# Scratch output of the rank counts: two alternating buffers, a separate tie region, and a wait between rank steps

A Trainium2 kernel in raw Bass, reviewed for correctness before it was run.

## The reference

~~~python
import numpy as np
import jax
import jax.numpy as jnp
def _softmax(x, axis=-1):
    return jax.nn.softmax(x, axis=axis)
def _gelu(x):
    return jax.nn.gelu(x, approximate=True)
def _silu(x):
    return jax.nn.silu(x)
def _sigmoid(x):
    return jax.nn.sigmoid(x)
def _layernorm(x, axis=-1, eps=1e-05):
    m = jnp.mean(x, axis=axis, keepdims=True)
    v = jnp.var(x, axis=axis, keepdims=True)
    return (x - m) / jnp.sqrt(v + eps)
def _scatter_add(tgt, idx, src, axis=0):
    return tgt.at[idx].add(src)
def _segment_sum(src, seg, n):
    return jax.ops.segment_sum(src, seg, n)
kernel_name = 'mk_adj_ffn_d1_adj_r2_0653f6'
def setup_inputs(seed: int=0):
    np.random.seed(seed)
    _w = jnp.asarray
    def _rec_inputs():
        import jax
        import jax.numpy as jnp
        _gk = jax.random.key(seed)
        x = 7.22e-05 + 1 * jax.random.normal(jax.random.fold_in(_gk, 1), (8, 1024, 128), jnp.float32)
        _w = (1.0 + jnp.arange(1024, dtype=jnp.float32)) ** (-0.5)
        _w = _w / _w.mean()
        _pij = jnp.clip(0.0078125 * _w[:, None] * _w[None, :], 0.0, 1.0)
        _a = jax.random.uniform(jax.random.fold_in(_gk, 2), (8, 1024, 1024)) < _pij
        _a = jnp.logical_or(_a, jnp.swapaxes(_a, -1, -2))
        _a = jnp.logical_or(_a, jnp.eye(1024, dtype=bool))
        _af = _a.astype(jnp.float32)
        adj = _af
        return (x, adj)
    x, adj = _rec_inputs()
    def _L0_gnn_setup():
        import jax, jax.numpy as jnp
        import numpy as np
        from jax import lax
        DIM = 128
        EPS = 1e-05
        def _bn(h, g, b, m, v):
            scale = g / jnp.sqrt(v + EPS)
            return h * scale[None, :, None] + (b - m * scale)[None, :, None]
        def _conv1d(h, w, pad):
            return lax.conv_general_dilated(h, w, window_strides=(1,), padding=[(pad, pad)], dimension_numbers=('NCH', 'OIH', 'NCH'))
        key = jax.random.key(seed)
        ks = jax.random.split(key, 16)
        bs, n, d = (16, 1024, DIM)
        s = 0.05
        return {'x': jax.random.normal(ks[0], (bs, n, d), jnp.float32), 'mask': jnp.ones((bs, n, n), jnp.float32), 'w_se': jax.random.normal(ks[1], (3, d), jnp.float32) * s, 'b_se': jnp.zeros((3,), jnp.float32), 'conv1_w': jax.random.normal(ks[2], (d, d, 1), jnp.float32) * s, 'bn1_g': jnp.ones((d,), jnp.float32), 'bn1_b': jnp.zeros((d,), jnp.float32), 'bn1_m': jnp.zeros((d,), jnp.float32), 'bn1_v': jnp.ones((d,), jnp.float32), 'conv2_w': jax.random.normal(ks[3], (d, d, 17), jnp.float32) * s, 'bn2_g': jnp.ones((d,), jnp.float32), 'bn2_b': jnp.zeros((d,), jnp.float32), 'bn2_m': jnp.zeros((d,), jnp.float32), 'bn2_v': jnp.ones((d,), jnp.float32), 'w_msg': jax.random.normal(ks[4], (d, d), jnp.float32) * s, 'b_msg': jnp.zeros((d,), jnp.float32), 'w_ih': jax.random.normal(ks[5], (3 * d, 2 * d), jnp.float32) * s, 'b_ih': jnp.zeros((3 * d,), jnp.float32), 'w_hh': jax.random.normal(ks[6], (3 * d, d), jnp.float32) * s, 'b_hh': jnp.zeros((3 * d,), jnp.float32)}
    _L0_gnn_all = _L0_gnn_setup()
    _L0_gnn_in = {k: v for k, v in _L0_gnn_all.items() if k in ('w_se', 'b_se', 'conv1_w', 'bn1_g', 'bn1_b', 'bn1_m', 'bn1_v', 'conv2_w', 'bn2_g', 'bn2_b', 'bn2_m', 'bn2_v', 'w_msg', 'b_msg', 'w_ih', 'b_ih', 'w_hh', 'b_hh')}
    del _L0_gnn_all
    def _L0_ffn_setup():
        import jax, jax.numpy as jnp
        import numpy as np
        B, S, D = (8, 2048, 128)
        H = 4 * D
        CAPACITY = 0.5
        key = jax.random.key(seed)
        ks = jax.random.split(key, 6)
        x = jax.random.normal(ks[0], (B, S, D), dtype=jnp.float32)
        attention_mask = jnp.zeros((B, 1, 1, S), dtype=jnp.float32)
        wr = jax.random.normal(ks[1], (D, 1), dtype=jnp.float32) * 0.02
        br = jnp.zeros((1,), dtype=jnp.float32)
        w1 = jax.random.normal(ks[2], (D, H), dtype=jnp.float32) * 0.02
        b1 = jnp.zeros((H,), dtype=jnp.float32)
        w2 = jax.random.normal(ks[3], (H, D), dtype=jnp.float32) * 0.02
        b2 = jnp.zeros((D,), dtype=jnp.float32)
        return {'x': x, 'attention_mask': attention_mask, 'wr': wr, 'br': br, 'w1': w1, 'b1': b1, 'w2': w2, 'b2': b2}
    _L0_ffn_all = _L0_ffn_setup()
    _L0_ffn_in = {k: v for k, v in _L0_ffn_all.items() if k in ('attention_mask', 'wr', 'br', 'w1', 'b1', 'w2', 'b2')}
    del _L0_ffn_all
    return {'x': x, 'adj': adj, 'L0_gnn_w_se': _L0_gnn_in['w_se'], 'L0_gnn_b_se': _L0_gnn_in['b_se'], 'L0_gnn_conv1_w': _L0_gnn_in['conv1_w'], 'L0_gnn_bn1_g': _L0_gnn_in['bn1_g'], 'L0_gnn_bn1_b': _L0_gnn_in['bn1_b'], 'L0_gnn_bn1_m': _L0_gnn_in['bn1_m'], 'L0_gnn_bn1_v': _L0_gnn_in['bn1_v'], 'L0_gnn_conv2_w': _L0_gnn_in['conv2_w'], 'L0_gnn_bn2_g': _L0_gnn_in['bn2_g'], 'L0_gnn_bn2_b': _L0_gnn_in['bn2_b'], 'L0_gnn_bn2_m': _L0_gnn_in['bn2_m'], 'L0_gnn_bn2_v': _L0_gnn_in['bn2_v'], 'L0_gnn_w_msg': _L0_gnn_in['w_msg'], 'L0_gnn_b_msg': _L0_gnn_in['b_msg'], 'L0_gnn_w_ih': _L0_gnn_in['w_ih'], 'L0_gnn_b_ih': _L0_gnn_in['b_ih'], 'L0_gnn_w_hh': _L0_gnn_in['w_hh'], 'L0_gnn_b_hh': _L0_gnn_in['b_hh'], 'L0_ffn_attention_mask': _L0_ffn_in['attention_mask'], 'L0_ffn_wr': _L0_ffn_in['wr'], 'L0_ffn_br': _L0_ffn_in['br'], 'L0_ffn_w1': _L0_ffn_in['w1'], 'L0_ffn_b1': _L0_ffn_in['b1'], 'L0_ffn_w2': _L0_ffn_in['w2'], 'L0_ffn_b2': _L0_ffn_in['b2']}
def reference(x, adj, L0_gnn_w_se, L0_gnn_b_se, L0_gnn_conv1_w, L0_gnn_bn1_g, L0_gnn_bn1_b, L0_gnn_bn1_m, L0_gnn_bn1_v, L0_gnn_conv2_w, L0_gnn_bn2_g, L0_gnn_bn2_b, L0_gnn_bn2_m, L0_gnn_bn2_v, L0_gnn_w_msg, L0_gnn_b_msg, L0_gnn_w_ih, L0_gnn_b_ih, L0_gnn_w_hh, L0_gnn_b_hh, L0_ffn_attention_mask, L0_ffn_wr, L0_ffn_br, L0_ffn_w1, L0_ffn_b1, L0_ffn_w2, L0_ffn_b2):
    import jax
    import jax.numpy as jnp
    def _L0_gnn_ref(x, mask, w_se, b_se, conv1_w, bn1_g, bn1_b, bn1_m, bn1_v, conv2_w, bn2_g, bn2_b, bn2_m, bn2_v, w_msg, b_msg, w_ih, b_ih, w_hh, b_hh):
        import jax, jax.numpy as jnp
        import numpy as np
        from jax import lax
        DIM = 128
        EPS = 1e-05
        def _bn(h, g, b, m, v):
            scale = g / jnp.sqrt(v + EPS)
            return h * scale[None, :, None] + (b - m * scale)[None, :, None]
        def _conv1d(h, w, pad):
            return lax.conv_general_dilated(h, w, window_strides=(1,), padding=[(pad, pad)], dimension_numbers=('NCH', 'OIH', 'NCH'))
        d = x.shape[-1]
        xc = jnp.transpose(x, (0, 2, 1))
        h = _bn(_conv1d(xc, conv1_w, 0), bn1_g, bn1_b, bn1_m, bn1_v)
        h = jax.nn.relu(h)
        h = _bn(_conv1d(h, conv2_w, 8), bn2_g, bn2_b, bn2_m, bn2_v)
        x_conv = jnp.transpose(jax.nn.relu(h + xc), (0, 2, 1))
        s = x @ w_se.T + b_se
        sq = jnp.sum(s * s, axis=-1)
        dist = sq[:, :, None] + sq[:, None, :] - 2.0 * jnp.einsum('bnd,bmd->bnm', s, s)
        A = jnp.exp(-dist) * mask
        msg = jax.nn.relu(x @ w_msg.T + b_msg)
        x_nmp = jnp.einsum('bnm,bmd->bnd', A, msg)
        x_in = jnp.concatenate([x_conv, x_nmp], axis=-1)
        gi = x_in @ w_ih.T + b_ih
        gh = x @ w_hh.T + b_hh
        gi_r, gi_z, gi_n = (gi[..., :d], gi[..., d:2 * d], gi[..., 2 * d:])
        gh_r, gh_z, gh_n = (gh[..., :d], gh[..., d:2 * d], gh[..., 2 * d:])
        r = jax.nn.sigmoid(gi_r + gh_r)
        z = jax.nn.sigmoid(gi_z + gh_z)
        nn_ = jnp.tanh(gi_n + r * gh_n)
        return (1.0 - z) * nn_ + z * x
    def _L0_ffn_ref(x, attention_mask, wr, br, w1, b1, w2, b2):
        import jax, jax.numpy as jnp
        import numpy as np
        B, S, D = (8, 2048, 128)
        H = 4 * D
        CAPACITY = 0.5
        b, s, d = x.shape
        weights = (jnp.einsum('bsd,do->bso', x, wr) + br)[..., 0]
        k = max(1, int(CAPACITY * s))
        kk = k - 1 if k > 1 else 1
        _, idx = jax.lax.top_k(weights, k)
        sel_idx = idx[:, :kk]
        sel = jnp.take_along_axis(x, sel_idx[:, :, None], axis=1)
        h = jax.nn.gelu(jnp.einsum('bkd,dh->bkh', sel, w1) + b1)
        y = jnp.einsum('bkh,hd->bkd', h, w2) + b2
        w_sel = jnp.take_along_axis(weights, sel_idx, axis=1)
        y = y * w_sel[..., None]
        batch_idx = jnp.arange(b)[:, None]
        processed = jnp.zeros_like(x).at[batch_idx, sel_idx].set(y)
        return processed + x
    x = x + _L0_gnn_ref(_layernorm(x, axis=-1), adj, L0_gnn_w_se, L0_gnn_b_se, L0_gnn_conv1_w, L0_gnn_bn1_g, L0_gnn_bn1_b, L0_gnn_bn1_m, L0_gnn_bn1_v, L0_gnn_conv2_w, L0_gnn_bn2_g, L0_gnn_bn2_b, L0_gnn_bn2_m, L0_gnn_bn2_v, L0_gnn_w_msg, L0_gnn_b_msg, L0_gnn_w_ih, L0_gnn_b_ih, L0_gnn_w_hh, L0_gnn_b_hh)
    x = x + _L0_ffn_ref(_layernorm(x, axis=-1), L0_ffn_attention_mask, L0_ffn_wr, L0_ffn_br, L0_ffn_w1, L0_ffn_b1, L0_ffn_w2, L0_ffn_b2)
    return x
_drawn_inputs = setup_inputs
def setup_inputs(seed=0):
    import zlib
    import numpy as np
    out = dict(_drawn_inputs(seed))
    spreads = {'L0_gnn_b_se': (0.0, 0.8),
     'L0_gnn_bn1_g': (1.0, 0.6),
     'L0_gnn_bn1_b': (0.0, 0.489),
     'L0_gnn_bn1_m': (0.0, 0.44),
     'L0_gnn_bn1_v': (1.0, 0.6),
     'L0_gnn_bn2_g': (1.0, 0.6),
     'L0_gnn_bn2_b': (0.0, 0.751),
     'L0_gnn_bn2_m': (0.0, 0.687),
     'L0_gnn_bn2_v': (1.0, 0.6),
     'L0_gnn_b_msg': (0.0, 0.1),
     'L0_gnn_b_ih': (0.0, 0.278),
     'L0_gnn_b_hh': (0.0, 0.388),
     'L0_ffn_b1': (0.0, 0.8),
     'L0_ffn_b2': (0.0, 0.8)}
    factors = {'L0_ffn_wr': 8.0, 'L0_ffn_w1': 8.0, 'L0_ffn_w2': 8.0}
    for name, (base, spread) in spreads.items():
        noise = np.random.default_rng([zlib.crc32(name.encode()), seed]).standard_normal(out[name].shape)
        drawn = base * np.exp(spread * noise) if base else spread * noise
        out[name] = jnp.asarray(drawn.astype(out[name].dtype))
    for name, factor in factors.items():
        out[name] = (out[name] * factor).astype(out[name].dtype)
    return out
~~~

## The kernel before

This version failed with a data race:

~~~text
RaceCondition: Single-core race (core 0)
WRITE(junk) without proper synchronization with prior op WRITE(junk) which is DVE instruction #191, but this WRITE is only synchronized with DVE instructions through #188.
Prior Instruction I-2156 : DVE TensorScalarPtr wait:S[W_ok]>=2 out=[dt.bfloat16@junk_set:[[1024, 128], [1, 1024]], dt.float32@acc_set+8:[[24, 128], [1, 1]]] in=[dt.float32@W_set:[[1024, 128], [1, 1024]], dt.float32@R_set+256:[[4128, 128], [1, 1]]] op0=AluOpType.is_gt reverse0=False op1=AluOpType.add reverse1=False apply_transpose=False is_tensor_scalar_addr=False is_scalar_tensor_tensor=False is_tensor_tensor_scan=False negate_second_output=False 
Current Instruction I-2157 : DVE TensorScalarPtr out=[dt.bfloat16@junk_set:[[1024, 128], [1, 128]], dt.float32@acc_set+16:[[24, 128], [1, 1]]] in=[dt.float32@W_set:[[1024, 128], [1, 128]], dt.float32@R_set+256:[[4128, 128], [1, 1]], dt.float32@cst_set+128:[[262, 128], [1, 128]]] op0=AluOpType.is_equal reverse0=False op1=AluOpType.mult reverse1=False apply_transpose=False is_tensor_scalar_addr=False is_scalar_tensor_tensor=True is_tensor_tensor_scan=False negate_second_output=False  update:S[rank_ok]++1
~~~

Parts that the change does not touch are left out, as marked.

~~~python
from contextlib import ExitStack
import numpy as np
import concourse.bass as bass
from concourse import mybir
F32 = mybir.dt.float32
F32R = mybir.dt.float32r
BF16 = mybir.dt.bfloat16
U32, I32 = mybir.dt.uint32, mybir.dt.int32
ALU = mybir.AluOpType
ACT = mybir.ActivationFunctionType
P = 128
B = 8
N = 1024
T = N // P
D = 128
HALF = 512
NH = N // HALF
TH = HALF // P
K2 = 17
PAD = K2 // 2
HID = 4 * D
HT = HID // D
NU = T * NH
S = 3
EPS = 1e-5
KEEP = N // 2 - 1
NE, NA = 2, 4
NX = 4
ROW = 2 * D + 2
R_W, R_AT = 2 * D, 2 * D + 1
NXS = 3
LAG = 3
W_AT = 11
EARLY = {11: 0, 13: 1, 15: 2}
C_ID, C_TRI, C_MASK = 0, P, 2 * P
U_HI, U_LO, U_ONE, V_HI, V_LO, V_ONE = range(6)
N_CONST = 2 * P + 6
def constants():
    c = np.zeros((P, N_CONST), np.float32)
    c[:, C_ID:C_ID + P] = np.eye(P)
    c[:, C_TRI:C_TRI + P] = np.tril(np.ones((P, P)), -1)
    m = c[:, C_MASK:]
    for j in range(2):
        for i in range(S):
            r = S * j + i
            m[0 + r, U_HI] = 1
            m[32 + r, U_LO] = 1
            for q in (0, 32):
                m[q + r, V_HI if j == 0 else V_LO] = -2
            m[64 + r, U_HI if j == 0 else U_LO] = 1
            m[64 + r, V_ONE] = 1
            m[96 + r, U_ONE] = 1
            m[96 + r, V_HI if j == 0 else V_LO] = 1
    return c
(V_G1, V_B1, V_M1, V_V1, V_G2, V_B2, V_M2, V_V2) = range(8)
V_BIH, V_BHH, V_F1, V_F2, V_BR, V_BSE, V_MSG = 8, 11, 14, 18, 19, 20, 21
V_WR = V_MSG + D
N_LOADED = V_WR + D
V_SC1, V_SC2, V_SH1, V_SH2, V_T1, V_T2, V_GB, V_NHB, V_EXP = (
    N_LOADED + k for k in (0, 1, 2, 3, 4, 5, 6, 8, 9))
N_VEC = V_EXP + T
W_C1, W_SE, W_MSG, W_IH = 0, D, 2 * D, 3 * D
W_HH, W_F1 = W_IH + 6 * D, W_IH + 9 * D
W_F2 = W_F1 + HID
N_W = W_F2 + HID
def rows_of_embedding(a):
    r = np.zeros((P,) + a.shape[1:], a.dtype)
    for q in range(4):
        for j in range(2):
            r[32 * q + S * j:32 * q + S * (j + 1)] = a
    return r
def lay_out(i):
    g = {k.split("_", 1)[1]: np.asarray(v) for k, v in i.items() if k.startswith("L0_")}
    vecs = [g["gnn_bn1_g"], g["gnn_bn1_b"], g["gnn_bn1_m"], g["gnn_bn1_v"],
            g["gnn_bn2_g"], g["gnn_bn2_b"], g["gnn_bn2_m"], g["gnn_bn2_v"],
            *g["gnn_b_ih"].reshape(3, D), *g["gnn_b_hh"].reshape(3, D),
            *g["ffn_b1"].reshape(HT, D), g["ffn_b2"], np.repeat(g["ffn_br"], P),
            rows_of_embedding(g["gnn_b_se"])]
    vec = np.concatenate([np.stack(vecs, 1), np.tile(g["gnn_b_msg"], (P, 1)),
                          np.tile(g["ffn_wr"].T, (P, 1))], 1)
    ih = g["gnn_w_ih"].reshape(3, D, 2, D).transpose(3, 0, 2, 1).reshape(D, 6 * D)
    hh = g["gnn_w_hh"].reshape(3, D, D).transpose(2, 0, 1).reshape(D, 3 * D)
    f2 = g["ffn_w2"].reshape(HT, P, D).transpose(1, 0, 2).reshape(P, HT * D)
    wall = np.concatenate([g["gnn_conv1_w"][:, :, 0].T, rows_of_embedding(g["gnn_w_se"]).T,
                           g["gnn_w_msg"].T, ih, hh, g["ffn_w1"], f2], 1)
    conv2 = g["gnn_conv2_w"].transpose(1, 2, 0).reshape(D, K2 * D)
    return vec, wall, conv2
def build(nc, x, adj, vectors, weights, conv2_w, const, out):
    ctx = ExitStack()
    with ctx:
        def sb(name, shape, dt=F32):
            return ctx.enter_context(nc.sbuf_tensor(name, shape, dt))
        def bank(name):
            return ctx.enter_context(nc.psum_tensor(name, [P, HALF], F32))
        def sem(name):
            return ctx.enter_context(nc.semaphore(name))
        def f32(ap):
            return ap.bitcast(F32)
        cst = sb("cst", [P, N_CONST])
        ident = cst[:, C_ID:C_ID + P]
        tril = cst[:, C_TRI:C_TRI + P]
        def mask(k):
            return cst[:, C_MASK + k:C_MASK + k + 1]
        vec = sb("vec", [P, N_VEC])
        def col(k, n=1):
            return vec[:, k:k + n]
        bmsg = col(V_MSG, D)
        wr = col(V_WR, D)
        wall = sb("wall", [P, 2, N_W], F32R)
        wc2 = sb("wc2", [P, 2, K2 * D], F32R)
        def weight(at):
            return lambda k: wall[:, k, at:at + D]
        xall = sb("xall", [P, NX, T, D])
        adjb = sb("adjb", [P, T, N])
        xn = sb("xn", [P, T, D])
        st = sb("st", [P, T, 6])
        msum, mdif, vsum, mean = (sb(n, [P, T]) for n in ("msum", "mdif", "vsum", "mean"))
        ve = sb("ve", [P, T])
        rstd = sb("rstd", [P, T])
        ve2 = sb("ve2", [P, T])
        mean2, rstd2 = sb("mean2", [P, B, T]), sb("rstd2", [P, B, T])
        xT = sb("xT", [P, 2, N])
        xTH = sb("xTH", [P, 2, N], F32R)
        xTL = sb("xTL", [P, 2, N], F32R)
        wk = sb("wk", [P, N])
        hH = sb("hH", [P, N + 2 * PAD], F32R)
        hL = sb("hL", [P, N + 2 * PAD], F32R)
        sH = sb("sH", [P, N], F32R)
        sL = sb("sL", [P, N], F32R)
        U = sb("U", [P, N], F32R)
        V = sb("V", [P, N], F32R)
        xcH = sb("xcH", [P, N], F32R)
        xcL = sb("xcL", [P, N], F32R)
        nmH, nmL = sH, sL
        msgF = sb("msgF", [P, T, D])
        tr = sb("tr", [P, NH, HALF])
        tz = sb("tz", [P, NH, HALF])
        ga = sb("ga", [P, NH, HALF])
        gn = sb("gn", [P, NH, HALF])
        E = tr
        A = [tz[:, 0, :], tz[:, 1, :], ga[:, 0, :], ga[:, 1, :]]
        flat = adjb[:, :, :].rearrange("p t n -> p (t n)")
        raw_w, raw_c2 = flat[:, 0:N_W], flat[:, N_W:N_W + K2 * D]
        g = flat[:, 0:2 * HT * HALF].rearrange("p (q j n) -> p q j n", q=2, j=HT)
        o = 2 * HT * HALF
        Xs = flat[:, o:o + NXS * TH * ROW].rearrange("p (s c r) -> p s c r", s=NXS, c=TH)
        Y = wk[:, :].rearrange("p (q n) -> p q n", q=2)
        O = xn[:, :, :].rearrange("p (q c) d -> p q c d", q=2)
        gH = [[t[:, half_] for t in (a, c) for half_ in (slice(0, HALF), slice(HALF, N))]
              for a, c in ((U, V), (xcH, xcL))]
        gL = [[t[:, half_] for t in (a, c) for half_ in (slice(0, HALF), slice(HALF, N))]
              for a, c in ((hH, hL), (sH, sL))]
        R = sb("R", [P, 2, T, ROW])
        W = sb("W", [P, N])
        junk = sb("junk", [P, N], BF16)
        acc = sb("acc", [P, 3, T])
        wv = sb("wv", [P, T])
        ridx = sb("ridx", [P, 2, T], U32)
        sel = [nc.dram_tensor(f"sel{b}", (HALF, ROW), F32).ap() for b in range(B)]
        N_PARAM = 9
        D0, D1 = bank("D0"), bank("D1")
        M0, M1 = bank("M0"), bank("M1")
        N0, N1 = bank("N0"), bank("N1")
        C0, C1 = bank("C0"), bank("C1")
        Db, Mb, Nb, Cb = (D0, D1), (M0, M1), (N0, N1), (C0, C1)
        w_in, c2_in, cst_in = sem("w_in"), sem("c2_in"), sem("cst_in")
        vec_in = sem("vec_in")
        x_in = [sem("x_in0"), sem("x_in1")]
        x0_in = sem("x0_in")
        adj_in = sem("adj_in")
        prep_pool, prep_dve = sem("prep_pool"), sem("prep_dve")
        wH_ok, wL_ok = sem("wH_ok"), sem("wL_ok")
        stats1, rstd_ok, xn_ok = sem("stats1"), sem("rstd_ok"), sem("xn_ok")
        mom1, mom2, agg = sem("mom1"), sem("mom2"), sem("agg")
        xT_ps, xT_ok, xTH_ok, xTL_ok = sem("xT_ps"), sem("xT_ok"), sem("xTH_ok"), sem("xTL_ok")
        c1_ps, h_ok, hH_ok, hL_ok = sem("c1_ps"), sem("h_ok"), sem("hH_ok"), sem("hL_ok")
        s_ps, s_ok, sH_ok, sL_ok = sem("s_ps"), sem("s_ok"), sem("sH_ok"), sem("sL_ok")
        UV0_ok, UV_ok = sem("UV0_ok"), sem("UV_ok")
        m_ps, mb_ok, msg_ok, c2_ok = sem("m_ps"), sem("mb_ok"), sem("msg_ok"), sem("c2_ok")
        st2, mo21, mo22, agg2, rstd2_ok = (sem("st2"), sem("mo21"), sem("mo22"), sem("agg2"),
                                           sem("rstd2_ok"))
        c2_ps, pre_ok, xcH_ok, xcL_ok = sem("c2_ps"), sem("pre_ok"), sem("xcH_ok"), sem("xcL_ok")
        d_ps, exp_ok, k_ps, A_ok, nm_ps = (sem("d_ps"), sem("exp_ok"), sem("k_ps"), sem("A_ok"),
                                           sem("nm_ps"))
        nmH_ok, nmL_ok = sem("nmH_ok"), sem("nmL_ok")
        gate_ps = sem("gate_ps")
        tr_ok, tz_ok, ga_ok, gn_ok = sem("tr_ok"), sem("tz_ok"), sem("ga_ok"), sem("gn_ok")
        q1_ok, q2_ok, d_ok, e_ok, o_ok = (sem("q1_ok"), sem("q2_ok"), sem("d_ok"), sem("e_ok"),
                                          sem("o_ok"))
        back_ps, x1_ok = sem("back_ps"), sem("x1_ok")
        xn2_ok, base_ok, row_id, prod_ok, dot_ok, w_ok = (
            sem("xn2_ok"), sem("base_ok"), sem("row_id"), sem("prod_ok"), sem("dot_ok"), sem("w_ok"))
        wt_ps, W_ok, rank_ok, sum_ok, ridx_ok = (sem("wt_ps"), sem("W_ok"), sem("rank_ok"),
                                                 sem("sum_ok"), sem("ridx_ok"))
        sel_out = [sem("sel_out0"), sem("sel_out1")]
        base_out = [sem("base_out0"), sem("base_out1")]
        sel_in = [sem(f"sel_in{k}") for k in range(NXS)]
        t_ps, xsH_ok, xsL_ok = sem("t_ps"), sem("xsH_ok"), sem("xsL_ok")
        f1_ps, g_ok, gH_ok, gL_ok = sem("f1_ps"), sem("g_ok"), sem("gH_ok"), sem("gL_ok")
        y_ps, y_ok, yb_ps, O_ok = sem("y_ps"), sem("y_ok"), sem("yb_ps"), sem("O_ok")
        out_done = [sem("out_done0"), sem("out_done1")]
        def wait(eng, s, b, per, k):
            v = b * per + k
            if not isinstance(v, int) or v > 0:
                eng.wait_ge(s, v)
        block = ctx.enter_context(nc.Block())
        def over_batches(eng, step):
            for b in range(B):
                step(b, b % 2, b == 0, b == B - 1)
        def tile(h, k):
            return slice(h * HALF + k * P, h * HALF + (k + 1) * P)
        def half(h):
            return slice(h * HALF, (h + 1) * HALF)
        x_v = x.rearrange("b (t p) d -> b p t d", p=P)
        adj_v = adj.rearrange("b (t p) m -> b p t m", p=P)
        out_v = out.rearrange("b (t p) d -> b p t d", p=P)
        out_rows = out.rearrange("b n d -> (b n) d")
        def scattered(q, b):
            wait_sel, wait_base = 16 * T * (b // 2), 16 * (b // 2)
            return (sel_out[q], wait_sel), (base_out[q], wait_base)
        PIECES = [(raw_w[:, 0:W_IH], wall[:, :, 0:W_IH]), (raw_c2, wc2[:, :, :]),
                  (raw_w[:, W_IH:], wall[:, :, W_IH:])]
        @block.sync
        def _(sp):
            def load_x(b):
                if b > 1:
                    sp.wait_ge(x_in[b % 2], 16 * (b // 2))
                sp.dma_start(xall[:, b % NX, :, :], x_v[b]).then_inc(x_in[b % 2], 16)
            def load_adj(b):
                if b == 0:
                    sp.wait_ge(wL_ok, len(PIECES))
                else:
                    sp.wait_ge(k_ps, NU * b)
                sp.dma_start(adjb[:, :, :], adj_v[b]).then_inc(adj_in, 16)
            def store_base(b):
                sp.wait_ge(base_ok, b + 1)
                if b > 1:
                    sp.wait_ge(base_out[b % 2], 16 * (b // 2))
                sp.dma_start(out_v[b], R[:, b % 2, :, D:2 * D]).then_inc(base_out[b % 2], 16)
            def load_sel(b):
                sp.wait_ge(sel_out[b % 2], 16 * T * (b // 2 + 1))
                if b >= NXS:
                    o_ = b - NXS
                    sp.wait_ge(out_done[o_ % 2], 16 * TH * (o_ // 2 + 1))
                sp.dma_start(Xs[:, b % NXS, :, :], sel[b].rearrange("(c p) r -> p c r", p=P)).then_inc(
                    sel_in[b % NXS], 16)
            for h, landed in ((0, x0_in), (1, x_in[0])):
                hs = slice(h * TH, (h + 1) * TH)
                sp.dma_start(xall[:, 0, hs, :], x_v[0][:, hs]).then_inc(landed, 16)
            sp.dma_start(cst[:, :], const).then_inc(cst_in, 16)
            sp.dma_start(vec[:, 0:N_LOADED], vectors).then_inc(vec_in, 16)
            sp.dma_start(raw_w, weights).then_inc(w_in, 16)
            sp.dma_start(raw_c2, conv2_w).then_inc(c2_in, 16)
            load_x(1)
            load_adj(0)
            for b in range(2, NX):
                load_x(b)
            for b in range(B):
                if b > 0:
                    store_base(b - 1)
                    if b + NX - 1 < B:
                        load_x(b + NX - 1)
                if b < B - 1:
                    load_adj(b + 1)
            sp.wait_ge(k_ps, NU * B)
            for b in range(NXS):
                load_sel(b)
            store_base(B - 1)
            for b in range(NXS, B):
                load_sel(b)
            for q in range(2):
                sp.wait_ge(base_out[q], 16 * (B // 2))
                sp.wait_ge(out_done[q], 16 * TH * (B // 2))
        @block.gpsimd
        def _(pool):
            nc.gpsimd.memset(col(V_EXP, T), -0.5).then_inc(prep_pool, 1)
            pool.wait_ge(prep_pool, 1)
            def inv_std(b):
                wait(pool, agg, b, 1, 1)
                nc.gpsimd.tensor_tensor(rstd[:, :], ve[:, :], col(V_EXP, T), ALU.pow).then_inc(rstd_ok, 1)
            def inv_std2(b):
                wait(pool, agg2, b, 1, 1)
                nc.gpsimd.tensor_tensor(rstd2[:, b, :], ve2[:, :], col(V_EXP, T), ALU.pow).then_inc(rstd2_ok, 1)
            inv_std(0)
            pool.wait_ge(vec_in, 16)
            for n, (vv, tt) in enumerate(((V_V1, V_T1), (V_V2, V_T2))):
                nc.gpsimd.tensor_scalar(col(tt), col(vv), EPS, None, ALU.add).then_inc(prep_pool, 1)
                pool.wait_ge(prep_pool, 2 + 2 * n)
                nc.gpsimd.tensor_tensor(col(tt), col(tt), col(V_EXP), ALU.pow).then_inc(prep_pool, 1)
            def row_numbers(b, q):
                for s_, v in scattered(q, b):
                    if v > 0:
                        pool.wait_ge(s_, v)
                nc.gpsimd.iota(R[:, q, :, R_AT:R_AT + 1].bitcast(I32), [[P, T], [1, 1]], base=b * N,
                               channel_multiplier=1).then_inc(row_id, 1)
            def base_rows(b, q):
                pool.wait_ge(xn2_ok, b + 1)
                nc.gpsimd.tensor_tensor(R[:, q, :, D:2 * D], xall[:, b % NX, :, :], R[:, q, :, 0:D],
                                        ALU.add).then_inc(base_ok, 1)
            def rows_by_rank(b, q):
                pool.wait_ge(ridx_ok, b + 1)
# ... lines 302 to 304 left out
                for t in range(T):
                    nc.gpsimd.indirect_dma_start(
                        sel[b], bass.IndirectOffsetOnAxis(ap=ridx[:, q, t:t + 1], axis=0),
                        R[:, q, t, :], None, bounds_check=HALF - 1,
                        oob_is_err=False).then_inc(sel_out[q], 16)
            def rows_home(b, p):
                pool.wait_ge(base_out[p], 16 * (b // 2 + 1))
                for c in range(TH):
# ... lines 313 to 315 left out
                    nc.gpsimd.indirect_dma_start(
                        out_rows, bass.IndirectOffsetOnAxis(ap=at, axis=0), O[0:n, p, c, :], None,
                        bounds_check=B * N - 1, oob_is_err=False).then_inc(out_done[p], 16)
            def step(b, q, first, last):
# ... lines 320 to 488 left out
        def _(dve):
            TS, TT, STT = nc.vector.tensor_scalar, nc.vector.tensor_tensor, nc.vector.scalar_tensor_tensor
            def moments(b, mean, ve, stats, mom1, mom2, agg):
# ... lines 492 to 496 left out
                wait(dve, stats, b, T, T)
                TT(msum[:, :], me, mo, ALU.add)
                TT(mdif[:, :], me, mo, ALU.subtract)
                TS(vsum[:, :], ve_, 1.0 / D, EPS, ALU.mult, ALU.add).then_inc(mom1, 1)
                wait(dve, mom1, b, 1, 1)
                TS(mean, msum[:, :], 0.5, None, ALU.mult)
                STT(mdif[:, :], mdif[:, :], 0.25, mdif[:, :], ALU.mult, ALU.mult)
                STT(vsum[:, :], vo, 1.0 / D, vsum[:, :], ALU.mult, ALU.add).then_inc(mom2, 1)
                wait(dve, mom2, b, 1, 1)
                TT(ve, vsum[:, :], mdif[:, :], ALU.add).then_inc(agg, 1)
            def moments1(b):
                moments(b, mean[:, :], ve[:, :], stats1, mom1, mom2, agg)
            def moments2(b):
                wait(dve, x1_ok, b, NH, NH)
                moments(b, mean2[:, b, :], ve2[:, :], st2, mo21, mo22, agg2)
            def normalise(b):
                wait(dve, rstd_ok, b, 1, 1)
                for t in range(T):
                    i = TS(xn[:, t, :], xall[:, b % NX, t, :], mean[:, t:t + 1], rstd[:, t:t + 1],
                           ALU.subtract, ALU.mult)
                    if t % TH == TH - 1:
                        i.then_inc(xn_ok, 1)
            moments1(0)
            normalise(0)
            dve.wait_ge(vec_in, 16)
            dve.wait_ge(prep_pool, 5)
            n_dve = 0
            def small(ins, chained=True):
                nonlocal n_dve
                ins.then_inc(prep_dve, 1)
                n_dve += 1
                if chained:
                    dve.wait_ge(prep_dve, n_dve)
            small(TT(col(V_SC1), col(V_G1), col(V_T1), ALU.mult), False)
            small(TT(col(V_SC2), col(V_G2), col(V_T2), ALU.mult))
            small(TT(col(V_T1), col(V_M1), col(V_SC1), ALU.mult), False)
            small(TT(col(V_T2), col(V_M2), col(V_SC2), ALU.mult))
            small(TT(col(V_SH1), col(V_B1), col(V_T1), ALU.subtract), False)
            small(TT(col(V_SH2), col(V_B2), col(V_T2), ALU.subtract), False)
            small(TT(col(V_GB, 2), col(V_BIH, 2), col(V_BHH, 2), ALU.add))
            small(TS(col(V_GB, 2), col(V_GB, 2), 0.5, None, ALU.mult), False)
            small(TS(col(V_NHB), col(V_BHH + 2), 0.5, None, ALU.mult), False)
            assert n_dve == N_PARAM
            def lo_of_weights(n):
                raw, dst = PIECES[n]
                dve.wait_ge(wH_ok, n + 1)
                TT(dst[:, 1], raw, f32(dst[:, 0]), ALU.subtract).then_inc(wL_ok, 1)
            lo_of_weights(0)
            def zero_pads():
                for hb in (hH, hL):
                    nc.vector.memset(f32(hb[:, 0:PAD]), 0.0)
                    i = nc.vector.memset(f32(hb[:, PAD + N:]), 0.0)
                i.then_inc(prep_dve, 1)
            zero_pads()
            def lo_of_xT(b, q):
                for h in range(NH):
                    wait(dve, xT_ok, b, NH, h + 1)
                    wait(dve, xTH_ok, b, NH, h + 1)
                    TT(xTL[:, q, half(h)], xT[:, q, half(h)], f32(xTH[:, q, half(h)]),
                       ALU.subtract).then_inc(xTL_ok, 1)
            def lo_of_h(b):
                for h in range(NH):
                    hs = slice(PAD + h * HALF, PAD + (h + 1) * HALF)
                    wait(dve, h_ok, b, NH, h + 1)
                    wait(dve, hH_ok, b, NH, h + 1)
                    TT(hL[:, hs], wk[:, half(h)], f32(hH[:, hs]), ALU.subtract).then_inc(hL_ok, 1)
            def new_gate(b, h):
                ni = D0 if h == 0 else N0
                wait(dve, tr_ok, b, NH, h + 1)
                STT(ga[:, h, :], tr[:, h, :], 1.0, ga[:, h, :], ALU.add, ALU.mult).then_inc(q1_ok, 1)
                wait(dve, q1_ok, b, NH, h + 1)
                wait(dve, gate_ps, b, 8, 4 * h + 4)
                TT(ga[:, h, :], ga[:, h, :], ni[:, :], ALU.add).then_inc(q2_ok, 1)
            def blend(b, h, q):
                wait(dve, gn_ok, b, NH, h + 1)
                TT(ga[:, h, :], xT[:, q, half(h)], gn[:, h, :], ALU.subtract).then_inc(d_ok, 1)
                wait(dve, d_ok, b, NH, h + 1)
                wait(dve, tz_ok, b, NH, h + 1)
                STT(ga[:, h, :], tz[:, h, :], 1.0, ga[:, h, :], ALU.add, ALU.mult).then_inc(e_ok, 1)
                wait(dve, e_ok, b, NH, h + 1)
                STT(gn[:, h, :], ga[:, h, :], 0.5, gn[:, h, :], ALU.mult, ALU.add).then_inc(o_ok, 1)
            def add_msg_bias(b):
                for h in range(NH):
                    wait(dve, m_ps, b, NH, h + 1)
                    if h == 0:
                        wait(dve, nm_ps, b - 1, NU, NU)
                    TT(msgF[:, h * TH:(h + 1) * TH, :], Db[h][:, :].rearrange("p (t d) -> p t d", t=TH),
                       bmsg.unsqueeze(1).broadcast_to([P, TH, D]), ALU.add).then_inc(mb_ok, 1)
            def distance_operands(b):
                for h in range(NH):
                    hs = half(h)
                    wait(dve, sH_ok, b, NH, h + 1)
                    TT(sL[:, hs], wk[:, hs], f32(sH[:, hs]), ALU.subtract).then_inc(sL_ok, 1)
                for h in range(NH):
                    hs = half(h)
                    wait(dve, sL_ok, b, NH, h + 1)
                    wait(dve, UV0_ok, b, 2 * NH, 2 * h + 2)
                    STT(U[:, hs], f32(sL[:, hs]), mask(U_LO), f32(U[:, hs]), ALU.mult, ALU.add).then_inc(UV_ok, 1)
                    STT(V[:, hs], f32(sL[:, hs]), mask(V_LO), f32(V[:, hs]), ALU.mult, ALU.add).then_inc(UV_ok, 1)
            def state_to_nodes(b, bank_):
                for h in range(NH):
                    wait(dve, back_ps, b, NH, h + 1)
                    xs = xall[:, b % NX, h * TH:(h + 1) * TH, :]
                    TT(xs, xs, bank_[h][:, :].rearrange("p (t d) -> p t d", t=TH), ALU.add).then_inc(x1_ok, 1)
            def conv_pre(b, h, q):
                hs = half(h)
                wait(dve, c2_ok, b, NH, h + 1)
                TT(wk[:, hs], wk[:, hs], xT[:, q, hs], ALU.add).then_inc(pre_ok, 1)
            def conv_lo(b, h):
                hs = half(h)
                wait(dve, xcH_ok, b, NH, h + 1)
                STT(xcL[:, hs], wk[:, hs], 0.0, f32(xcH[:, hs]), ALU.max, ALU.subtract).then_inc(xcL_ok, 1)
            def weigh(b, u):
                wait(dve, exp_ok, b, NU, u + 1)
                wait(dve, k_ps, b, NU, u + 1)
                wait(dve, nm_ps, b, NU, u + 1 - NA)
                TT(A[u % NA], E[:, u % NE, :], Mb[u % NH][:, :], ALU.mult).then_inc(A_ok, 1)
            def lo_of_nmp(b):
                for h in range(NH):
                    wait(dve, nmH_ok, b, NH, h + 1)
                    TT(nmL[:, half(h)], Nb[h][:, :], f32(nmH[:, half(h)]), ALU.subtract).then_inc(nmL_ok, 1)
            def normalise2(b, q, ts):
                if ts[0] == 0:
                    wait(dve, rstd2_ok, b, 1, 1)
                    wait(dve, x1_ok, b, NH, NH)
                    for s_, v in scattered(q, b):
                        if v > 0:
                            dve.wait_ge(s_, v)
                for t in ts:
                    i = TS(R[:, q, t, 0:D], xall[:, b % NX, t, :], mean2[:, b, t:t + 1],
                           rstd2[:, b, t:t + 1], ALU.subtract, ALU.mult)
                if ts[-1] == T - 1:
                    i.then_inc(xn2_ok, 1)
            def products(b, q, h):
                wait(dve, xn2_ok, b, 1, 1)
                ts = slice(h * TH, (h + 1) * TH)
                TT(W[:, half(h)].rearrange("p (t d) -> p t d", t=TH), R[:, q, ts, 0:D],
                   wr.unsqueeze(1).broadcast_to([P, TH, D]), ALU.mult).then_inc(prod_ok, 1)
            def node_weights(b, q):
                wait(dve, prod_ok, b, NH, NH)
                nc.vector.tensor_reduce(wv[:, :], W[:, :].rearrange("p (t d) -> p t d", t=T), mybir.AxisListType.X,
                                        ALU.add).then_inc(dot_ok, 1)
                wait(dve, dot_ok, b, 1, 1)
                TS(R[:, q, :, R_W], wv[:, :], col(V_BR), None, ALU.add).then_inc(w_ok, 1)
            def rank(b, q, t):
                w = R[:, q, t, R_W:R_W + 1]
                if t == 0:
                    wait(dve, W_ok, b, NH, NH)
                    wait(dve, ridx_ok, b - 1, 1, 1)
                else:
                    TS(junk[:, 0:t * P], W[:, 0:t * P], w, None, ALU.is_ge, ALU.add,
                       accum_out=acc[:, 0, t:t + 1])
                TS(junk[:, t * P:], W[:, t * P:], w, None, ALU.is_gt, ALU.add, accum_out=acc[:, 1, t:t + 1])
                i = STT(junk[:, t * P:(t + 1) * P], W[:, t * P:(t + 1) * P], w, tril, ALU.is_equal, ALU.mult,
                        accum_out=acc[:, 2, t:t + 1])
                i.then_inc(rank_ok, 1)
            def indices(b, q):
                wait(dve, rank_ok, b, T, T)
                TT(acc[:, 1, :], acc[:, 1, :], acc[:, 2, :], ALU.add).then_inc(sum_ok, 1)
                wait(dve, sum_ok, b, 1, 1)
                if b > 1:
                    dve.wait_ge(sel_out[q], 16 * T * (b // 2))
                TT(ridx[:, q, :], acc[:, 0, :], acc[:, 1, :], ALU.add).then_inc(ridx_ok, 1)
            lo_of_xT(0, 0)
            lo_of_weights(1)
            def step(b, q, first, last):
                lo_of_h(b)
                if not first:
                    new_gate(b - 1, 1)
                add_msg_bias(b)
                if first:
                    lo_of_weights(2)
                else:
                    blend(b - 1, 1, 1 - q)
                distance_operands(b)
                if b > 1:
                    for t in (5, 6, 7):
                        rank(b - 2, q, t)
                    indices(b - 2, q)
                if not last:
                    dve.wait_ge(x_in[1 - q], (b + q) * 8 + 16)
                    moments1(b + 1)
                if not first:
                    state_to_nodes(b - 1, Nb)
                if not last:
                    normalise(b + 1)
                if not first:
                    moments2(b - 1)
                conv_pre(b, 0, q)
                for u in range(NU):
                    weigh(b, u)
                    if u == 4:
                        conv_lo(b, 0)
                    if u == 6:
                        conv_pre(b, 1, q)
                    if u == 9:
                        conv_lo(b, 1)
                    if not first:
                        if u < 4:
                            normalise2(b - 1, 1 - q, (2 * u, 2 * u + 1))
                        if u == 5:
                            products(b - 1, 1 - q, 0)
                        if u == 7:
                            products(b - 1, 1 - q, 1)
                        if u == 8:
                            node_weights(b - 1, 1 - q)
                        if u == NU - 1:
                            rank(b - 1, 1 - q, 0)
                lo_of_nmp(b)
                if not last:
                    lo_of_xT(b + 1, 1 - q)
                if not first:
                    rank(b - 1, 1 - q, 1)
                    rank(b - 1, 1 - q, 2)
                new_gate(b, 0)
                if not first:
                    rank(b - 1, 1 - q, 3)
                blend(b, 0, q)
                if not first:
                    rank(b - 1, 1 - q, 4)
            over_batches(dve, step)
            def lo_of_sel(b, p):
                wait(dve, xsH_ok, b, 1, 1)
                TT(xTL[:, 0, half(p)], Db[p][:, :], f32(xTH[:, 0, half(p)]), ALU.subtract).then_inc(xsL_ok, 1)
            def lo_of_gelu(b, p, j):
                wait(dve, gH_ok, b, HT, j + 1)
                wait(dve, y_ps, b - 2, 1, 1)
                TT(gL[p][j], g[:, p, j, :], f32(gH[p][j]), ALU.subtract).then_inc(gL_ok, 1)
            def updated_rows(b, p):
                wait(dve, yb_ps, b, 1, 1)
                if b > 1:
                    dve.wait_ge(out_done[p], 16 * TH * (b // 2))
                for c in range(TH):
                    xs = Xs[:, b % NXS, c, :]
                    STT(O[:, p, c, :], M0[:, c * P:(c + 1) * P], xs[:, R_W:R_W + 1], xs[:, D:2 * D], ALU.mult,
                        ALU.add).then_inc(O_ok, 1)
            def last_routing(k):
                if k == 0:
                    state_to_nodes(B - 1, (M1, N1))
                if k == 1:
                    moments2(B - 1)
                if k == 2:
                    rank(B - 2, 0, 5)
                    rank(B - 2, 0, 6)
                if k == 3:
                    rank(B - 2, 0, 7)
                    indices(B - 2, 0)
                if k == 4:
                    normalise2(B - 1, 1, tuple(range(T)))
                if k == 5:
                    products(B - 1, 1, 0)
                    products(B - 1, 1, 1)
                    node_weights(B - 1, 1)
                if 10 <= k < 10 + T:
                    rank(B - 1, 1, k - 10)
                if k == 10 + T:
                    indices(B - 1, 1)
            def ffn_step(b, q, first, last):
                if first:
                    new_gate(B - 1, 1)
                    lo_of_sel(0, 0)
                    blend(B - 1, 1, 1)
                for j in range(HT):
                    lo_of_gelu(b, q, j)
                    if j == 1 and not last:
                        lo_of_sel(b + 1, 1 - q)
                    if j == 2 and not first:
                        updated_rows(b - 1, 1 - q)
                    last_routing(HT * b + j)
            over_batches(dve, ffn_step)
            updated_rows(B - 1, 1)
        @block.tensor
        def _(pe):
            MM, TR = nc.tensor.matmul, nc.tensor.transpose
            def three(out_, wgt, hi, lo, start, stop):
                MM(out_, wgt(0), hi, start=start, stop=False)
                MM(out_, wgt(0), lo, start=False, stop=False)
                return MM(out_, wgt(1), hi, start=False, stop=stop)
            def nodes_to_features(b):
                for h in range(NH):
                    wait(pe, xn_ok, b, NH, h + 1)
                    for k in range(TH):
                        i = TR(Db[h][:, k * P:(k + 1) * P], xn[:, h * TH + k, :], ident)
                    i.then_inc(xT_ps, 1)
            def conv1(b, q):
                wait(pe, q2_ok, b - 1, NH, 1)
                for h in range(NH):
                    wait(pe, xTL_ok, b, NH, h + 1)
                    three(Db[h][:, :], weight(W_C1), xTH[:, q, half(h)], xTL[:, q, half(h)],
                          True, True).then_inc(c1_ps, 1)
            def embedding(b, q):
                wait(pe, tz_ok, b - 1, NH, 1)
                for h in range(NH):
                    three(Mb[h][:, :], weight(W_SE), xTH[:, q, half(h)], xTL[:, q, half(h)],
# ... lines 791 to 820 left out
            def row_of_weights(b, q, h, bank_):
                wait(pe, w_ok, b, 1, 1)
                for k in range(TH):
                    w = R[:, q, h * TH + k, R_W:R_W + 1]
                    i = TR(bank_[:, k * P:(k + 1) * P], w.broadcast_to([P, P]), ident)
                i.then_inc(wt_ps, 1)
# ... lines 827 to 857 left out
            def gru(b, h, q):
                r, z, ni, nh = (M0, M1, D0, D1) if h == 0 else (C0, C1, N0, N1)
                hs = half(h)
                X = (xTH[:, q, hs], xTL[:, q, hs])
                XC = (xcH[:, hs], xcL[:, hs])
                NM = (nmH[:, hs], nmL[:, hs])
# ... lines 864 to 970 left out
def kernel(**inputs):
# ... lines 972 to 978 left out
    for name, a in given.items():
        a = np.ascontiguousarray(a)
        arrays[f"in_{name}"] = a
        args.append(nc.dram_tensor(f"in_{name}", a.shape, mybir.dt.from_np(a.dtype), kind="ExternalInput").ap())
    args.append(nc.dram_tensor("out_0", (B, N, D), F32, kind="ExternalOutput").ap())
# ... lines 984 to 987 left out
~~~

## The change

The routing step ranks each node by counting the weights ahead of it. Three Vector instructions per tile of 128 nodes do this, and each must write an elementwise result nobody reads. The change gives that scratch two buffers chosen by `t % 2` and gives the tie count its own 128 columns past `N`, so the three writes of one tile never overlap. A wait on `rank_ok` holds tile `t` until tile `t - 2` has finished, so a buffer is reused only after its earlier writes are ordered, and adjacent tiles can still run back to back.

~~~diff
--- before.py
+++ after.py
@@ -151,9 +151,9 @@
         gL = [[t[:, half_] for t in (a, c) for half_ in (slice(0, HALF), slice(HALF, N))]
               for a, c in ((hH, hL), (sH, sL))]
         R = sb("R", [P, 2, T, ROW])
         W = sb("W", [P, N])
-        junk = sb("junk", [P, N], BF16)
+        junk = sb("junk", [P, 2, N + P], BF16)
         acc = sb("acc", [P, 3, T])
         wv = sb("wv", [P, T])
         ridx = sb("ridx", [P, 2, T], U32)
         sel = [nc.dram_tensor(f"sel{b}", (HALF, ROW), F32).ap() for b in range(B)]
@@ -638,17 +638,18 @@
                                         ALU.add).then_inc(dot_ok, 1)
                 wait(dve, dot_ok, b, 1, 1)
                 TS(R[:, q, :, R_W], wv[:, :], col(V_BR), None, ALU.add).then_inc(w_ok, 1)
             def rank(b, q, t):
-                w = R[:, q, t, R_W:R_W + 1]
+                w, k = R[:, q, t, R_W:R_W + 1], t % 2
+                wait(dve, rank_ok, b, T, t - 1)
                 if t == 0:
                     wait(dve, W_ok, b, NH, NH)
                     wait(dve, ridx_ok, b - 1, 1, 1)
                 else:
-                    TS(junk[:, 0:t * P], W[:, 0:t * P], w, None, ALU.is_ge, ALU.add,
+                    TS(junk[:, k, 0:t * P], W[:, 0:t * P], w, None, ALU.is_ge, ALU.add,
                        accum_out=acc[:, 0, t:t + 1])
-                TS(junk[:, t * P:], W[:, t * P:], w, None, ALU.is_gt, ALU.add, accum_out=acc[:, 1, t:t + 1])
-                i = STT(junk[:, t * P:(t + 1) * P], W[:, t * P:(t + 1) * P], w, tril, ALU.is_equal, ALU.mult,
+                TS(junk[:, k, t * P:N], W[:, t * P:], w, None, ALU.is_gt, ALU.add, accum_out=acc[:, 1, t:t + 1])
+                i = STT(junk[:, k, N:], W[:, t * P:(t + 1) * P], w, tril, ALU.is_equal, ALU.mult,
                         accum_out=acc[:, 2, t:t + 1])
                 i.then_inc(rank_ok, 1)
             def indices(b, q):
                 wait(dve, rank_ok, b, T, T)
~~~

## The check

The check is the build for the chip, then a run in the instruction-level simulator with its race detector on. The run must end, and the outputs must be finite and agree with the reference within bounds. The ways it can end:

A. it passes
B. a data race: two accesses to the same memory (SBUF, PSUM or DRAM) that nothing orders, a PSUM bank conflict among them
C. a semaphore race: a wait that different increments can meet, or an increment or clear that is not ordered with a wait and can change what the wait sees
D. deadlock or hang: instructions wait on each other for ever, whether the build finds the cycle, the simulator stops, or the run times out
E. NaN or inf turns up in an output or on the way
F. wrong values: finite, but they differ from the reference by more than the check allows
G. a read of memory that was never written or still holds another tile's data, or an access out of bounds
H. the build refuses the kernel: no space, an operand or instruction that the hardware rules do not allow, or a check of the builder such as low-precision accumulation
I. the chip stops the program with an error

## The review, before the run

**junk within one tile.** The three outputs are `junk[:, k, 0:t*P]`, `junk[:, k, t*P:N]` and `junk[:, k, N:]`. They cover columns 0..tP, tP..1024 and 1024..1152, which are disjoint for every t. The reported pair, the `is_gt` write against the tie write at t = 0, is now 0..1024 against 1024..1152.

**junk across tiles.** `rank_ok` rises once per tile, on the last of the three instructions. Tile t of batch b waits for `b*T + t - 1`, which is the count after tile t-2.
- At t = 0 the value is 8b-1, the count after tile 6 of batch b-1, the last user of buffer 0.
- At t = 1 it is 8b, the count after tile 7, the last user of buffer 1.
- For b = 0 the values -1 and 0 are skipped by `if not isinstance(v, int) or v > 0`, and neither buffer has an earlier user.

The old message counts the tie write as only "synchronized with DVE instructions through #188". A wait on the third instruction therefore also covers the two before it.

**Order of calls and deadlock.** Step b runs tiles 5, 6, 7 of batch b-2 and `indices(b-2)`, then tiles 0 to 4 of batch b-1. `last_routing` finishes batch 6 at k = 2 and 3, and runs batch 7 at k = 10 to 17. Program order is always (b, t) ascending. When tile t waits, b*8+t increments precede it in the queue and it needs b*8+t-1. The Vector queue cannot block itself. All increments come from this one queue, so no semaphore race appears.

**acc.** Each tile writes its own column. `indices` waits for `rank_ok` at T(b+1), then `sum_ok`. The next batch's t = 0 waits `ridx_ok` before any column is rewritten. Later tiles inherit that order.

**W and R.** `products` of the next batch overwrites `W` only after `indices` has waited for all eight tiles. The pointer scalar `R[:, q, t, R_W:R_W + 1]` is ordered through `W_ok`, which depends on `w_ok`. `normalise2` waits for the scatter and base store before reusing an `R` half.

**Space.** junk grows from 2048 to 4608 bytes per partition. Summing every `sb` call gives about 201,700 bytes. The Trainium skill's page "SBUF — State Buffer" leaves about 208 KiB usable, or 212,992 bytes, so it fits.

**Shapes.** The slices are 2-D, unit step and start at partition 0. `junk[:, k, N:]` has 128 columns, matching `tril` and the W slice.

**Rank arithmetic.** Earlier tiles use `is_ge`, the own and later tiles use `is_gt`, and equal weights in the own tile are masked by the strict lower triangle. The sum is a stable descending rank, matching `top_k` ties. Counts up to 1023 are exact in float32.

**Least trusted place.** At t = 0 the `is_ge` instruction is skipped, so `rank` never writes `acc[:, 0, 0]`. `indices` nevertheless reads `acc[:, 0, :]` whole. The column must be zeroed once elsewhere.

Counting visible Vector instructions up to the first rank gives exactly 190 before the reported #191, with 15 per `moments`. No hidden Vector memset fits. The visible Pool prelude has only the `V_EXP` memset. A zeroing can only sit in the omitted Pool and Scalar lines 320–488.

If it is absent, NaN reaches the rank of the first 128 nodes at `indices(0)`, in step 2. The earlier run stopped before that point and gives no evidence.

**Other residue.** Index use, scatter, later batches and the feed-forward phase also lie beyond the earlier stop. The visible waits there look consistent, for example `sel_out` at 128 per batch and parity. The Scalar side and most of the Tensor side cannot be read.

The change itself closes the reported race. The doubt is confined to code not shown, and the explicit `t == 0` branch suggests its author considered that column.

Chances: A 46%, B 14%, C 2%, D 4%, E 11%, F 7%, G 13%, H 2%, I 1%.

Forecast: A.

## The result

The version read memory that it had not written, or went out of bounds.

~~~text
RuntimeError: Attempt to read data for sbuf tensor acc (id: 43) accessed memory that's partially uninitialized
~~~

## The repair

A later version passed the same check. Against the failing version:

~~~diff
--- before.py
+++ after.py
@@ -537,18 +537,19 @@
             small(TS(col(V_GB, 2), col(V_GB, 2), 0.5, None, ALU.mult), False)
             small(TS(col(V_NHB), col(V_BHH + 2), 0.5, None, ALU.mult), False)
             assert n_dve == N_PARAM
             def lo_of_weights(n):
                 raw, dst = PIECES[n]
                 dve.wait_ge(wH_ok, n + 1)
                 TT(dst[:, 1], raw, f32(dst[:, 0]), ALU.subtract).then_inc(wL_ok, 1)
             lo_of_weights(0)
             def zero_pads():
+                nc.vector.memset(acc[:, 0, 0:1], 0.0)
                 for hb in (hH, hL):
                     nc.vector.memset(f32(hb[:, 0:PAD]), 0.0)
                     i = nc.vector.memset(f32(hb[:, PAD + N:]), 0.0)
                 i.then_inc(prep_dve, 1)
             zero_pads()
             def lo_of_xT(b, q):
                 for h in range(NH):
                     wait(dve, xT_ok, b, NH, h + 1)
                     wait(dve, xTH_ok, b, NH, h + 1)
~~~

## Why

**The fault.** `acc` has three planes of eight columns, one column per tile. In `rank`, plane 0 is written only on the `else` branch:

`TS(junk[:, k, 0:t * P], W[:, 0:t * P], w, None, ALU.is_ge, ALU.add, accum_out=acc[:, 0, t:t + 1])`

That branch runs for t = 1 to 7. At t = 0 there are no earlier tiles, so the instruction is skipped and `acc[:, 0, 0]` gets no value. Planes 1 and 2 are written for all eight tiles by the `is_gt` and `is_equal` instructions.

`indices` reads whole planes. Its first instruction adds plane 2 into plane 1, and every column of both has been written. Its second is

`TT(ridx[:, q, :], acc[:, 0, :], acc[:, 1, :], ALU.add)`

Here seven of the eight columns of plane 0 hold data and one does not. That matches "sbuf tensor acc" and "partially uninitialized".

**When.** Step 1 calls `rank` for batch 0 with t = 0 to 4. Step 2 calls it with t = 5, 6, 7 and then calls `indices(b - 2, q)`, which is batch 0. Among the printed lines that is the first read of plane 0, so it is the read the code predicts. The message names neither the instruction nor the trip.

**Why it appeared now.** The kernel before has the same skipped branch and the same whole-plane read. Its run stopped at the race between the `is_gt` and tie writes of a t = 0 tile: the printed outputs `acc_set+8` and `acc_set+16` are `acc[:, 1, 0]` and `acc[:, 2, 0]`. Those instructions precede any `indices`. The new junk layout and the wait on `rank_ok` got the run past that point. They did not create the fault, and the repair leaves them as they are.

**The repair.** One line does the work:

`nc.vector.memset(acc[:, 0, 0:1], 0.0)`

It is a cure and does more than quiet the checker. Zero is the right count for tile 0, because the number of earlier-tile weights at or above `w` is an empty sum. Among the printed lines nothing else writes that column: `indices` stores into plane 1 and `ridx`, and later batches rewrite only columns 1 to 7 of plane 0. One memset before the batches therefore serves all eight.

The memset carries no `then_inc`. It stands ahead of the pad memsets on the same engine, the last of which raises `prep_dve`, so no semaphore count moves. The passing run shows that the race detector accepts its order before `indices`. The other lines of the diff are unchanged context.

The passing run also suggests that in the simulator `accum_out` needs no prior value. Columns 1 to 7 of plane 0, and all of planes 1 and 2, still have no visible initialisation, and that version passed.

**What stays open.** Which instruction raised the error is inferred from the code. What the chip's SBUF would have held in that column was not run.

## On a chip

By the code it could do harm: whatever SBUF held in `acc[:, 0, 0]` would be added to the rank of the first 128 nodes of every batch. Their rows could then be scattered to wrong slots or dropped by `bounds_check=HALF - 1` with `oob_is_err=False`. A leftover zero would give the right answer by luck; this was not run, and nothing shown says what the column holds on a chip.

## The review in hindsight

The review named the cause and chose another letter. It wrote that at t = 0 "the `is_ge` instruction is skipped, so `rank` never writes `acc[:, 0, 0]`", named the whole-plane read in `indices`, and placed the first failure at `indices(0)` in step 2. It also saw that the earlier run "gives no evidence" on this point.

The step that went wrong is the closing one: "the explicit `t == 0` branch suggests its author considered that column." A branch that skips the write shows that the empty slice was handled. It does not show that the column was given a value. The review's own search had found no zeroing in the visible Vector or Pool code and had counted out a hidden Vector memset. It then rested the pass on a write that would have to stand in the omitted Pool and Scalar lines.

The visible code already leaned the other way. Vector waits for `prep_pool` at 5, and the visible Pool preparation accounts for all five increments: one memset and two pairs of add and power. No visible semaphore is set aside for a zeroed `acc`. That does not exclude a hidden writer, but it made the missing write likelier than 24 percent over G and E together.

The review expected NaN to reach the rank there; the tool refused the read instead. The run got past the old race, and the junk and `rank_ok` analysis was never contradicted.

## What to carry to other kernels

Where a loop skips a write on one trip and a later instruction reads the whole array, look for the line that fills the skipped element, and count it as missing until that line is found. When a change removes the fault that stopped a run, re-read everything after the old stopping point as code that has never run. If the skipped result is an empty sum, zero is the value to put there; check that nothing later overwrites that element and that the memset is ordered before the instruction that reads it.
